# A change to a kernel

A Trainium2 kernel in Tile. Each change is traced through the code before it is run; then its result is given, and at the end why.

## The inputs

From the reference program:

~~~python
kernel_name = 'mk_macaron_d1_jaxref_r4_484ca6'
~~~

The reference program's inputs, by name, type and shape:

~~~text
L0_attn_x: float32 [32, 512, 256]
L0_attn_Wq: float32 [256, 256]
L0_attn_Wk: float32 [256, 256]
L0_attn_Wv: float32 [256, 256]
L0_attn_Wf: float32 [256, 256]
L0_attn_g_norm_w: float32 [64]
L0_attn_Wo: float32 [256, 256]
L0_ffn_m1: float32 [256, 64]
L0_ffn_m2: float32 [64, 16, 64]
L0_ffn_mb: float32 [16, 64]
L0_ffn_w1: float32 [256, 16, 64]
L0_ffn_w2: float32 [64, 16, 256]
L0_ffn_b2: float32 [256]
~~~

## The kernel

This version passes the check below. Parts that the changes do not touch are left out, as marked.

~~~python
from contextlib import ExitStack
import concourse.bass as bass
import concourse.tile as tile
from concourse import mybir
from concourse._compat import with_exitstack
F32 = mybir.dt.float32
F32R = mybir.dt.float32r
BF16 = mybir.dt.bfloat16
I32 = mybir.dt.int32
AF = mybir.ActivationFunctionType
ALU = mybir.AluOpType
AX = mybir.AxisListType
PSUM = bass.MemoryType.PSUM
P = 128
LN_EPS = 1e-5
NORM_EPS = 1e-5
ROUND = 1.5 * 2.0**14
ROUND2 = 1.5 * 2.0**24
BIG = 2.0**120
F_MAX = 2.0**36
E_MAX = 2.0**98
NLV = 7
SF = 0
SE = NLV + 1
NSLOT = NLV + 2
def _tables():
    import numpy as np
    i = np.arange(P)[:, None]
    t = np.arange(P)[None, :]
    cum = np.zeros((P, 4, P), np.float32)
    cum[:, 0] = i <= t
    cum[:, 1] = -1.0 * (i > t)
    cum[:, 2] = 1.0
    cum[:, 3] = -1.0
    fi, gi = i % 64, t % 64
    pick = np.where(fi == gi, 1.0, 0.0) - np.where(fi < gi, 1.0, 0.0)
    pick = np.where(fi == 63, np.where(gi == 63, 0.0, -1.0), pick)
    pick = np.where(i // 64 == t // 64, pick, 0.0) * BIG
    tri = np.zeros((P, NSLOT, P), np.float32)
    am = np.zeros((P, NLV + 1, P), np.float32)
    tri[:, SF] = i > t
    tri[:, SE] = i <= t
    am[:, 0] = (i == t) & (t % 2 == 0)
    for lv in range(1, NLV + 1):
        n = 1 << lv
        h = n // 2
        late = t % n >= h
        ref = t // n * n + (h if lv == 1 else h - 1)
        tri[:, lv] = np.where(late, (i > ref) & (i <= t), (i > t) & (i <= ref))
        am[:, lv] = late & (i // n == t // n) & ((i % n < h) | ((lv == 1) & (i == t)))
    return {
        "cum": cum,
        "causal": (i <= t).astype(np.float32),
        "pick": pick.astype(np.float32),
        "ident": np.eye(P, dtype=np.float32),
        "tri": tri,
        "am": am,
    }
def _late(ap, lv):
    names = "abc"[: len(ap.shape) - 1]
    outer = " ".join(names)
    h = 1 if lv == 0 else 1 << (lv - 1)
    v = ap.rearrange(f"{outer} (n u h) -> {outer} n u h", u=2, h=h)
    idx = tuple([slice(None)] * (len(names) + 1) + [0 if lv == 0 else 1])
    return v[idx]
@with_exitstack
def macaron_kernel(
    ctx: ExitStack,
    tc: tile.TileContext,
    x: bass.AP,
    wq: bass.AP,
    wk: bass.AP,
    wv: bass.AP,
    wf: bass.AP,
    g_norm_w: bass.AP,
    wo: bass.AP,
    m1: bass.AP,
    m2: bass.AP,
    mb: bass.AP,
    w1: bass.AP,
    w2: bass.AP,
    b2: bass.AP,
    cum_d: bass.AP,
    causal_d: bass.AP,
    pick_d: bass.AP,
    ident_d: bass.AP,
    tri_d: bass.AP,
    am_d: bass.AP,
    out: bass.AP,
):
    nc = tc.nc
    NB, T, DM = x.shape
    H, DK = 4, 64
    NP = H // 2
    NCH = T // P
    KC = DM // P
    D1, D2 = mb.shape
    FF = D1 * D2
    NFC = FF // P
    DL = m1.shape[1]
    TU = 2 * P
    NU = T // TU
    G = 512 // D2
    def bc(ap, axis, n):
        a = ap.unsqueeze(axis)
        shape = list(a.shape)
        shape[axis] = n
        return a.to_broadcast(shape)
    cp = ctx.enter_context(tc.tile_pool(name="const", bufs=1))
    fast = ctx.enter_context(ExitStack())
    def pool(stack, name, bufs=1, psum=False):
        if psum:
            return stack.enter_context(tc.tile_pool(name=name, bufs=bufs, space=PSUM))
        return stack.enter_context(tc.tile_pool(name=name, bufs=bufs))
    fp, sp, kp = (pool(fast, n) for n in ("ffn", "seq", "chunk"))
    ps_m, ps_f, ps_a, ps_s = (
        pool(fast, n, k, True) for n, k in (("ps_m", 2), ("ps_f", 2), ("ps_a", 3), ("ps_s", 1))
    )
    xs = {}
    def load_x(b):
        t = sp.tile([P, NCH, DM], F32, tag="x", name=f"x_{b}", bufs=4)
        nc.sync.dma_start(out=t, in_=x[b].rearrange("(c p) d -> p c d", p=P))
        xs[b] = t
    def split(name, shape, src_load, tag, pool, bufs=1):
        st = pool.tile(shape, F32, tag=tag, name=f"st_{name}", bufs=bufs)
        src_load(st)
        hl = cp.tile([shape[0], 2] + shape[1:], F32R, tag=name, name=f"{name}_hl")
        nc.scalar.copy(hl[:, 0], st)
        nc.vector.tensor_sub(hl[:, 1], st, hl[:, 0])
        return hl
    ident = cp.tile([P, P], F32, tag="ident", name="ident")
    nc.sync.dma_start(out=ident, in_=ident_d)
    load_x(0)
    m1_hl = split(
        "m1", [P, KC, 2, DL],
        lambda st: [
            nc.sync.dma_start(out=st[:, :, u, :], in_=m1.rearrange("(kc p) l -> p kc l", p=P))
            for u in range(2)
        ], "xT", fp, 3,
    )
    m2_st = fp.tile([P, FF], F32, tag="hT", name="m2_st", bufs=2)
    for u in range(2):
        nc.sync.dma_start(out=m2_st[u * DL : (u + 1) * DL], in_=m2.rearrange("l a b -> l (a b)"))
    m2_a = cp.tile([P, FF], F32R, tag="m2a", name="m2_a")
    nc.scalar.copy(m2_a, m2_st)
    m2_b = cp.tile([DL + 2, FF], F32R, tag="m2b", name="m2_b")
    nc.vector.tensor_sub(m2_b[0:DL], m2_st[0:DL], m2_a[0:DL])
    mb_st = fp.tile([DL + 2, FF], F32, tag="hT", name="mb_st", bufs=2)
    mb_hi = fp.tile([DL + 2, FF], F32R, tag="eqT", name="mb_hi", bufs=3)
    for r in range(2):
        nc.sync.dma_start(
            out=mb_st[DL + r : DL + r + 1], in_=mb.rearrange("a b -> (a b)").unsqueeze(0)
        )
    rows = slice(DL, DL + 2)
    nc.scalar.copy(mb_hi[rows], mb_st[rows])
    sel = cp.tile([DL + 2, 1], F32, tag="sel", name="sel")
    nc.sync.dma_start(out=sel[rows], in_=ident_d[1:3, 2:3])
    nc.vector.scalar_tensor_tensor(
        m2_b[rows], mb_st[rows], sel[rows], mb_hi[rows], ALU.mult, ALU.subtract
    )
    sgn = cp.tile([DL + 2, 1], F32, tag="sgn", name="sgn")
    nc.vector.tensor_scalar(sgn[rows], sel[rows], 2.0, -1.0, ALU.mult, ALU.add)
    nc.vector.tensor_scalar(m2_b[rows], m2_b[rows], sgn[rows], None, ALU.mult)
    pick_f = kp.tile([P, P], F32, tag="aw", name="pick_f", bufs=5)
    nc.scalar.dma_start(out=pick_f, in_=pick_d)
    pick = cp.tile([P, P], BF16, tag="pick", name="pick")
    nc.vector.tensor_copy(pick, pick_f)
    w1_hl = split(
        "w1", [P, KC, FF],
        lambda st: nc.scalar.dma_start(out=st, in_=w1.rearrange("(kc p) a b -> p kc (a b)", p=P)),
        "hT", fp, 2,
    )
    w2_v = w2.rearrange("b (c u) m -> u b c m", u=2)
    w2_hl = split(
        "w2", [P, NFC, DM],
        lambda st: [
            nc.scalar.dma_start(out=st[u * D2 : (u + 1) * D2], in_=w2_v[u]) for u in range(2)
        ], "hT", fp, 2,
    )
    hb2 = cp.tile([P, DM], F32, tag="hb2", name="hb2")
    nc.scalar.dma_start(out=hb2, in_=b2.unsqueeze(0).to_broadcast([P, DM]))
    nc.vector.tensor_scalar_mul(hb2, hb2, 0.5)
    def proj(w):
        return lambda st: nc.sync.dma_start(out=st, in_=w.rearrange("(kc p) e -> p kc e", p=P))
    wq_hl = split("wq", [P, KC, DM], proj(wq), "qT", sp)
    wk_hl = split("wk", [P, KC, DM], proj(wk), "kT", sp)
    def load_vf(st):
        nc.sync.dma_start(out=st[:, :, 0:DM], in_=wv.rearrange("(kc p) e -> p kc e", p=P))
        nc.sync.dma_start(out=st[:, :, DM:], in_=wf.rearrange("(kc p) e -> p kc e", p=P))
    wvf_hl = split("wvf", [P, KC, 2 * DM], load_vf, "v", sp)
    gw = cp.tile([P, 1], F32, tag="gw", name="gw")
    for u in range(2):
        nc.sync.dma_start(out=gw[u * DK : (u + 1) * DK], in_=g_norm_w.unsqueeze(1))
    def load_wo(st):
        nc.sync.dma_start(out=st, in_=wo.rearrange("(kc p) e -> p kc e", p=P))
        nc.vector.tensor_scalar(st, st, gw, None, ALU.mult)
    wo_hl = split("wo", [P, KC, DM], load_wo, "ktok", sp)
    cum_st = sp.tile([P, 4, P], F32, tag="L", name="cum_st")
    nc.sync.dma_start(out=cum_st, in_=cum_d)
    cum = cp.tile([P, 4, P], F32R, tag="cum", name="cum")
    nc.scalar.copy(cum, cum_st)
    causal = cp.tile([P, P], F32, tag="causal", name="causal")
    nc.sync.dma_start(out=causal, in_=causal_d)
    one = cp.tile([P, 1], F32, tag="one", name="one")
    nc.gpsimd.memset(one, 1.0)
    eighth = cp.tile([P, 2], F32, tag="eighth", name="eighth")
    nc.gpsimd.memset(eighth[:, 0:1], 0.125)
    nc.gpsimd.memset(eighth[:, 1:2], -0.125)
    nc.scalar.preload_act_table_set("natural_log_exp_and_others")
    run = cp.tile([P, 8], F32, tag="run", name="run")
    nc.gpsimd.memset(run, 0.0)
    eqs, lr2s = [], []
    for n in range(2):
        t = cp.tile([P, D1, D2], BF16, tag=f"eq{n}", name=f"eq{n}")
        nc.gpsimd.memset(t.rearrange("p g d -> p (g d)"), 1.0)
        eqs.append(t)
        t = cp.tile([DL + 2, TU], F32R, tag=f"lr2{n}", name=f"lr2{n}")
        nc.gpsimd.memset(t.bitcast(F32), 1.0)
        lr2s.append(t)
    st = ps_s.tile([P, 2, NP, 2, DK], F32, tag="st", name="st")
    nc.vector.memset(st.rearrange("p i a u m -> p (i a u m)"), 0.0)
    def inv_sqrt(pool, var, n, scale, eps, name):
        v = pool.tile([P, n], F32, tag="rs_v", name=f"rsv_{name}", bufs=2)
        nc.vector.tensor_scalar(v, var, scale, eps, ALU.mult, ALU.add)
        return newton(pool, v, n, name)
    def newton(pool, v, n, name):
        y = pool.tile([P, n], F32, tag="rs_y", name=f"rsy_{name}", bufs=2)
        a = pool.tile([P, n], F32, tag="rs_a", name=f"rsa_{name}", bufs=2)
        nc.scalar.activation(y, v, AF.Ln)
        nc.scalar.activation(y, y, AF.Exp, scale=-0.5)
        nc.vector.tensor_mul(a, y, y)
        nc.vector.scalar_tensor_tensor(a, a, -0.5, v, ALU.mult, ALU.mult)
        nc.vector.scalar_tensor_tensor(y, a, 1.5, y, ALU.add, ALU.mult)
        return y
    def norm(xt, pool, name):
        st = pool.tile([P, NCH, 6], F32, tag="ln_st", name=f"st_{name}", bufs=2)
        mv = pool.tile([P, NCH, 2], F32, tag="ln_mv", name=f"mv_{name}", bufs=2)
        for c in range(NCH):
            nc.vector.bn_stats(st[:, c, :], xt[:, c, :])
            nc.vector.bn_aggr(mv[:, c, :], st[:, c, :])
        return mv, inv_sqrt(pool, mv[:, :, 1], NCH, 1.0, LN_EPS, name)
    def norm_transposed(xt, mv, rstd, c0, hi, lo, psum, tag, name):
        pt = psum.tile([P, KC, 2, P], F32, tag=tag, name=f"pxT_{name}")
        for n in range(2):
            c = c0 + n
            xn = kp.tile([P, DM], F32, tag="xn", name=f"xn_{name}_{c}", bufs=2)
# ... lines 247 to 251 left out
        ptv = pt.rearrange("p k n t -> p k (n t)")
        nc.scalar.copy(hi, ptv)
        nc.vector.tensor_sub(lo, ptv, hi)
    def mm3(o, ws, xs_, first=True, last=True, **kw):
        n = len(ws)
        for i in range(n):
            (wh, wl), (xh, xl) = ws[i], xs_[i]
            for j, (a, b_) in enumerate(((wh, xh), (wh, xl), (wl, xh))):
                nc.tensor.matmul(
                    o, a, b_, start=(first and i == 0 and j == 0),
                    stop=(last and i == n - 1 and j == 2), **kw,
                )
    n_eq, n_lr = [0], [0]
    def ffn_a(unit):
        xt, name, u, lnorm = unit["x"], unit["name"], unit["u"], unit["norm"]
        if u == 0:
            lnorm.append(norm(xt, fp, name))
            yield 0
        mv, rstd = lnorm[0]
        c0 = u * 2
        nm = f"{name}_{u}"
        xT = fp.tile([P, 2, KC, TU], F32R, tag="xT", name=f"xT_{nm}", bufs=3)
        unit["xT"] = xT
        norm_transposed(xt, mv, rstd, c0, xT[:, 0], xT[:, 1], ps_m, "ps", nm)
        nc.gpsimd.tensor_add(xt[:, c0 : c0 + 2, :], xt[:, c0 : c0 + 2, :], bc(hb2, 1, 2))
        yield 440
        pl = ps_m.tile([P, TU], F32, tag="ps", name=f"pl_{nm}")
# ... lines 279 to 283 left out
        lr = fp.tile([P, TU], F32R, tag="lr", name=f"lr_{nm}", bufs=2)
# ... lines 285 to 290 left out
        eqT = fp.tile([P, NFC, TU], BF16, tag="eqT", name=f"eqT_{nm}", bufs=3)
        unit["eqT"] = eqT
        for n in range(2):
            eq = eqs[n_eq[0] % 2]
            n_eq[0] += 1
            for hf in range(FF // 512):
                pm = ps_m.tile([P, G, D2], F32, tag="ps", name=f"pm_{nm}_{n}_{hf}")
                pmf = pm.rearrange("p g d -> p (g d)")
                cols = slice(hf * 512, (hf + 1) * 512)
                tok = slice(n * P, (n + 1) * P)
                nc.tensor.matmul(pmf, lr[:, tok], m2_a[:, cols], start=True, stop=False)
                nc.tensor.matmul(pmf, lr2[:, tok], m2_b[:, cols], start=False, stop=True)
                mx = fp.tile([P, G], F32, tag="mx", name=f"mx_{nm}_{n}_{hf}", bufs=2)
                nc.vector.tensor_reduce(mx, pm, AX.X, ALU.max)
                nc.vector.tensor_tensor(
                    eq[:, hf * G : (hf + 1) * G, 0 : D2 - 1], pm[:, :, 0 : D2 - 1],
                    bc(mx, 2, D2 - 1), ALU.is_equal,
                )
                yield 432
            nc.sync.dma_start_transpose(
                out=eqT[:, :, n * P : (n + 1) * P], in_=eq.rearrange("p g d -> p (g d)")
            )
    def ffn_w1(unit):
        xT, eqT = unit["xT"], unit["eqT"]
        nm = f"{unit['name']}_{unit['u']}"
        hT = fp.tile([P, 2, NFC, TU], F32R, tag="hT", name=f"hT_{nm}", bufs=2)
        unit["hT"] = hT
        for f2 in range(0, NFC, 2):
            pd = ps_f.tile([P, 2, TU], F32, tag="ps", name=f"pd_{nm}_{f2}")
            for i in range(2):
                fc = f2 + i
                fcols = slice(fc * P, (fc + 1) * P)
                nc.tensor.matmul(pd[:, i, :], pick, eqT[:, fc, :], start=True, stop=False)
                mm3(
                    pd[:, i, :],
                    [(w1_hl[:, 0, kc, fcols], w1_hl[:, 1, kc, fcols]) for kc in range(KC)],
                    [(xT[:, 0, kc], xT[:, 1, kc]) for kc in range(KC)], first=False,
                )
            hi, lo = hT[:, 0, f2 : f2 + 2, :], hT[:, 1, f2 : f2 + 2, :]
            nc.scalar.activation(hi, pd, AF.Relu)
            nc.vector.scalar_tensor_tensor(lo, pd, 0.0, hi, ALU.max, ALU.subtract)
            yield 1530
    def ffn_w2(unit):
        xt, hT, c0 = unit["x"], unit["hT"], unit["u"] * 2
        nm = f"{unit['name']}_{unit['u']}"
        po = ps_f.tile([P, 2, DM], F32, tag="ps", name=f"po_{nm}")
# ... lines 337 to 343 left out
        nc.vector.scalar_tensor_tensor(
            xt[:, c0 : c0 + 2, :], po, 0.5, xt[:, c0 : c0 + 2, :], ALU.mult, ALU.add
        )
        if unit["last"]:
            b = unit["b"]
            nc.sync.dma_start(
                out=out[b].rearrange("(c p) d -> p c d", p=P)[:, c0 : c0 + 2, :],
                in_=xt[:, c0 : c0 + 2, :],
            )
    def project_out(xt, o, rs, name):
        o_v = o.rearrange("p c (h e) -> p (c h) e", e=DK)
        oT = sp.tile([P, 2, KC, T], F32R, tag="X", name=f"oT_{name}")
        for u in range(NU):
            hs = slice(u * 2 * H, (u + 1) * 2 * H)
            nc.vector.tensor_tensor(o_v[:, hs], o_v[:, hs], bc(rs[:, hs], 2, DK), ALU.mult)
            pt = ps_a.tile([P, KC, 2, P], F32, tag="ps", name=f"poT_{name}_{u}")
# ... lines 360 to 369 left out
        for u in range(NU):
            py = ps_a.tile([P, 2, DM], F32, tag="ps", name=f"py_{name}_{u}")
# ... lines 372 to 381 left out
    def attention(b):
# ... lines 383 to 385 left out
        X = sp.tile([P, 2, KC, T], F32R, tag="X", name=f"X_{b}")
# ... lines 387 to 392 left out
        kT = sp.tile([P, NP, T], F32, tag="kT", name=f"kT_{b}")
        qT = sp.tile([P, NP, T], F32, tag="qT", name=f"qT_{b}")
        v = sp.tile([P, NCH, DM], F32, tag="v", name=f"v_{b}")
        L = sp.tile([P, NCH, DM], F32, tag="L", name=f"L_{b}")
        sums = sp.tile([P, 8], F32, tag="sums", name=f"sums_{b}", bufs=2)
        n_sum = NCH
        def project(w_hl, is_q, pr):
            cols = slice(pr * P, (pr + 1) * P)
            pp = ps_a.tile([P, T], F32, tag="ps", name=f"pqk_{b}_{pr}_{is_q}")
# ... lines 402 to 405 left out
            sg = sp.tile([P, T], F32, tag="sg", name=f"sg_{b}_{pr}_{is_q}", bufs=1)
# ... lines 407 to 409 left out
            if is_q:
                nc.vector.scalar_tensor_tensor(
                    qT[:, pr, :], pp, DK**-0.5, sg, ALU.mult, ALU.mult
                )
            else:
                nc.vector.tensor_mul(kT[:, pr, :], pp, sg)
        for c in range(NCH):
            pvf = ps_a.tile([P, 2 * DM], F32, tag="ps", name=f"pvf_{b}_{c}")
# ... lines 418 to 422 left out
            nc.scalar.activation(
                L[:, c, :], pvf[:, DM:], AF.Exp, scale=-1.0, accum_out=sums[:, c : c + 1]
            )
            nc.scalar.copy(v[:, c, :], pvf[:, 0:DM])
            yield 1300
        for pr in range(NP):
            project(wk_hl, False, pr)
            yield 1300
        for pr in range(NP):
# ... lines 432 to 434 left out
        Lhl = sp.tile([P, 2, NCH, DM], F32R, tag="X", name=f"Lhl_{b}")
# ... lines 436 to 443 left out
        ktok = sp.tile([P, NCH, DM], F32, tag="ktok", name=f"ktok_{b}")
        for c2 in range(0, NCH, 2):
            pk = ps_a.tile([P, 2, DM], F32, tag="ps", name=f"pk_{b}_{c2}")
# ... lines 447 to 454 left out
        ep = sp.tile([P, NCH, DM], F32, tag="ep", name=f"ep_{b}")
        sd = sp.tile([P, NCH, DM], F32, tag="sd", name=f"sd_{b}")
# ... lines 457 to 459 left out
        ):
            pc = ps_a.tile([P, 2, DM], F32, tag="ps", name=f"pc_{b}_{len(terms[0])}")
# ... lines 462 to 469 left out
            hl = sp.tile([P, 2, 2, DM], F32, tag="t1", name=f"hl_{b}_{len(terms[0])}")
# ... lines 471 to 473 left out
            for d, sign in ((e, -0.125), (g, 0.125)):
                t = sp.tile([P, 2, DM], F32, tag="sg", name=f"el_{b}_{len(terms[0])}_{sign}")
# ... lines 476 to 485 left out
        o = sp.tile([P, NCH, DM], F32, tag="t1", name=f"o_{b}")
        lsum = sp.tile([P, NCH, H], F32, tag="lsum", name=f"lsum_{b}", bufs=2)
        sts = [None]
        for c in range(NCH - 1):
# ... lines 490 to 498 left out
            t = kp.tile([P, 2, NP, P], F32, tag="sts", name=f"sts_{b}_{c}", bufs=2)
# ... lines 500 to 502 left out
        def block(c):
# ... lines 504 to 520 left out
            def token_pairs(k_, q_, name):
                res = []
                for u in range(2):
                    r = slice(u * DK, (u + 1) * DK)
                    pp = ps_a.tile([P, NP, P], F32, tag="ps", name=f"p{name}_{nm}_{u}")
# ... lines 526 to 529 left out
                    m = kp.tile([P, NP, P], F32, tag="aw", name=f"{name}_{nm}_{u}", bufs=5)
# ... lines 531 to 534 left out
            psd = ps_a.tile([P, NP, P], F32, tag="ps", name=f"psd_{nm}")
            for pr in range(NP):
                nc.tensor.transpose(psd[:, pr, :], sd[:, c, pr * P : (pr + 1) * P], ident)
            sdT = kp.tile([P, NP, P], F32, tag="sdT", name=f"sdT_{nm}", bufs=2)
            nc.scalar.copy(sdT, psd)
            yield 1090
            px = ps_a.tile([P, DM], F32, tag="ps", name=f"px_{nm}")
            by_pairs(px, a, sd, qT[:, :, tok], 0)
            p = kp.tile([P, H, DK], F32, tag="p", name=f"p_{nm}", bufs=2)
            pf = p.rearrange("p h m -> p (h m)")
            nc.vector.tensor_mul(pf, px, ep[:, c, :])
            nmx = kp.tile([P, H], F32, tag="nmx", name=f"nmx_{nm}", bufs=2)
# ... lines 547 to 554 left out
            ppT = ps_a.tile([P, NP, P], F32, tag="ps", name=f"ppT_{nm}")
            for pr in range(NP):
                nc.tensor.transpose(ppT[:, pr, :], pf[:, pr * P : (pr + 1) * P], ident)
            pT = kp.tile([P, NP, P], F32, tag="pT", name=f"pT_{nm}", bufs=2)
# ... lines 559 to 562 left out
            po = ps_a.tile([P, DM], F32, tag="ps", name=f"poa_{nm}")
# ... lines 564 to 566 left out
        live = [block(c) for c in range(NCH)]
        order = [live[0]]
# ... lines 569 to 579 left out
        sq = sp.tile([P, NCH, DM], F32, tag="ep", name=f"sq_{b}")
        nc.gpsimd.tensor_mul(sq, o, o)
        ss = sp.tile([P, NCH * H], F32, tag="ss", name=f"ss_{b}", bufs=2)
# ... lines 583 to 586 left out
        l2 = sp.tile([P, NCH * H], F32, tag="l2", name=f"l2_{b}", bufs=2)
# ... lines 588 to 592 left out
    def attention_any(xt):
        mv, rstd = norm(xt, sp, "any")
        X = sp.tile([P, 2, KC, T], F32R, tag="X", name="X")
        for u in range(NU):
            tok = slice(u * TU, (u + 1) * TU)
            norm_transposed(
                xt, mv, rstd, 2 * u, X[:, 0, :, tok], X[:, 1, :, tok], ps_a, "ps", f"any{u}"
            )
        kT = sp.tile([P, NP, T], F32, tag="kT", name="kT")
        for pr in range(NP):
            cols = slice(pr * P, (pr + 1) * P)
            for w_hl in (wq_hl, wk_hl):
                pp = ps_a.tile([P, 512], F32, tag="ps", name="pqk")
# ... lines 606 to 609 left out
                sg = sp.tile([P, T], F32, tag="sg", name="sg")
                nc.scalar.activation(sg, pp, AF.Exp, scale=-1.0)
                nc.vector.tensor_scalar_add(sg, sg, 1.0)
                nc.vector.reciprocal(sg, sg)
                if w_hl is wk_hl:
                    nc.vector.tensor_mul(kT[:, pr, :], pp, sg)
                    continue
                for u in range(2):
                    r = slice(u * DK, (u + 1) * DK)
# ... lines 619 to 623 left out
        v = sp.tile([P, NCH, DM], F32, tag="v", name="v")
        g8 = sp.tile([P, NCH, DM], F32, tag="g8", name="g8")
        s = sp.tile([P, NCH, DM], F32, tag="s", name="s")
        for c in range(NCH):
            pvf = ps_a.tile([P, 512], F32, tag="ps", name="pvf")
# ... lines 629 to 639 left out
        nc.scalar.activation(s, g8, AF.Exp, scale=0.125)
        nc.vector.tensor_scalar(s, s, -1.0, 1.0, ALU.mult, ALU.add)
        sT = sp.tile([P, NP, T], F32, tag="sT", name=f"sT", bufs=1)
        k = sp.tile([P, NCH, DM], F32, tag="k", name=f"k", bufs=1)
        for pr in range(NP):
            pt = ps_a.tile([P, 512], F32, tag="ps", name=f"psT_{pr}")
# ... lines 646 to 650 left out
        for c2 in range(0, NCH - 1, 2):
            pk = ps_a.tile([P, 2, DM], F32, tag="ps", name=f"pk_{c2}")
# ... lines 653 to 659 left out
        o = sp.tile([P, NCH, DM], F32, tag="o", name=f"o", bufs=1)
        hk = hv = None
        for c in range(NCH):
            tok = slice(c * P, (c + 1) * P)
            first_c, last_c = c == 0, c == NCH - 1
            nm = c
            d = kp.tile([P, NSLOT * DM + P], F32, tag="d", name=f"d_{nm}", bufs=1)
            for s0 in range(0, NSLOT, 2):
                pd = ps_a.tile([P, 512], F32, tag="ps", name=f"pdl_{nm}_{s0}")
                n = min(2, NSLOT - s0)
                for i in range(n):
                    nc.tensor.matmul(
                        pd[:, i * DM : (i + 1) * DM], tri[:, s0 + i, :], g8[:, c, :],
                        start=True, stop=True,
                    )
                w = n * DM
                if n == 1:
                    for h in range(H):
                        u, pr = h % 2, h // 2
                        nc.tensor.matmul(
                            pd[u * DK : (u + 1) * DK, w + pr * DK : w + (pr + 1) * DK],
                            ones, g8[:, c, h * DK : (h + 1) * DK], start=True, stop=True,
                        )
                    w += P
# ... lines 684 to 688 left out
            dT = kp.tile([P, NP, NLV + 1, P], F32, tag="dT", name=f"dT_{nm}", bufs=1)
            for pr in range(NP):
                for hf in range(2):
                    pd = ps_a.tile([P, 512], F32, tag="ps", name=f"pdT_{nm}_{pr}_{hf}")
                    nc.tensor.matmul(
                        pd, g8[:, c, pr * P : (pr + 1) * P],
                        tri[:, 1 + 4 * hf : 5 + 4 * hf, :].rearrange("p s t -> p (s t)"),
                        start=True, stop=True,
                    )
                    nc.scalar.activation(
# ... lines 699 to 701 left out
            sd = kp.tile([P, NLV + 1, DM], F32, tag="sd", name=f"sd_{nm}", bufs=1)
            nc.gpsimd.tensor_mul(sd, dd[:, 0 : NLV + 1, :], bc(s[:, c, :], 1, NLV + 1))
            sdT = kp.tile([P, NP, NLV, P], F32, tag="sdT", name=f"sdT_{nm}", bufs=1)
            nc.gpsimd.tensor_mul(sdT, dT[:, :, 0:NLV, :], bc(sT[:, :, tok], 2, NLV))
            pa = ps_a.tile([P, H, P], F32, tag="ps", name=f"pa_{nm}")
            for pr in range(NP):
                nc.tensor.matmul(
                    pa[:, 2 * pr : 2 * pr + 2, :], kT[:, pr, tok], q_bd[:, pr, c, :, :],
                    start=True, stop=True,
                )
            for l0 in range(0, NLV + 1, 2):
                a = kp.tile([P, 2, H, P], F32, tag="a", name=f"a_{nm}_{l0}", bufs=2)
# ... lines 714 to 716 left out
                px = ps_a.tile([P, 2, DM], F32, tag="ps", name=f"px_{nm}_{l0}")
                for h in range(H):
                    hc = slice(h * DK, (h + 1) * DK)
                    if l0 == 0:
                        nc.tensor.matmul(
                            px[:, 0, hc], a[:, 0, h, :], s[:, c, hc], start=True, stop=False
                        )
                        nc.tensor.matmul(
                            px[:, 0, hc], a[:, 1, h, :], sd[:, 1, hc], start=False, stop=True
                        )
                        if not first_c:
                            nc.tensor.matmul(
                                px[:, 1, hc], q_bd[:, h // 2, c, h % 2, :], hk[:, h // 2, :],
                                start=True, stop=True,
                            )
                    else:
                        for i in range(2):
                            nc.tensor.matmul(
                                px[:, i, hc], a[:, i, h, :], sd[:, l0 + i, hc],
                                start=True, stop=True,
                            )
                if l0 == 0:
                    nc.scalar.copy(dd[:, 1, :], px[:, 0, :])
                    if not first_c:
                        nc.vector.tensor_mul(dd[:, SE, :], dd[:, SE, :], px[:, 1, :])
                else:
                    nc.vector.tensor_mul(dd[:, l0 : l0 + 2, :], dd[:, l0 : l0 + 2, :], px)
            n = 3 if first_c else 4
            nc.gpsimd.tensor_add(dd[:, 1 : 1 + n, :], dd[:, 1 : 1 + n, :], dd[:, 5 : 5 + n, :])
            nc.gpsimd.tensor_add(dd[:, 1:3, :], dd[:, 1:3, :], dd[:, 3:5, :])
            p = kp.tile([P, H, DK], F32, tag="p", name=f"p_{nm}", bufs=2)
            pf = p.rearrange("p h m -> p (h m)")
            nc.gpsimd.tensor_add(pf, dd[:, 1, :], dd[:, 2, :])
            mx = kp.tile([P, H], F32, tag="amx", name=f"amx_{nm}", bufs=2)
            nc.vector.tensor_reduce(mx, p, AX.X, ALU.max)
            nc.vector.tensor_tensor(p, p, bc(mx, 2, DK), ALU.subtract)
            nc.scalar.activation(pf, pf, AF.Exp)
            sm = kp.tile([P, H], F32, tag="asm", name=f"asm_{nm}", bufs=2)
            nc.vector.tensor_reduce(sm, p, AX.X, ALU.add)
            nc.vector.reciprocal(sm, sm)
            nc.vector.tensor_tensor(p, p, bc(sm, 2, DK), ALU.mult)
            ppT = ps_a.tile([P, NP, P], F32, tag="ps", name=f"ppT_{nm}")
            for pr in range(NP):
                nc.tensor.transpose(ppT[:, pr, :], pf[:, pr * P : (pr + 1) * P], ident)
            pT = kp.tile([P, NP, P], F32, tag="pT", name=f"pT_{nm}", bufs=1)
            nc.scalar.copy(pT, ppT)
            end = kp.tile([P, NP], F32, tag="end", name=f"end_{nm}", bufs=2)
            nc.vector.tensor_copy(end, dT[:, :, NLV, P - 1])
            nc.vector.tensor_mul(dT[:, :, 1:, :], dT[:, :, 1:, :], bc(pT, 2, NLV))
            pat = p_at[c % 2]
            for l0 in range(0, NLV + 1, 4):
                pw = ps_r.tile([P, H, 4, P // 2], F32, tag="pw", name=f"pw_{nm}_{l0}")
                for lv in range(l0, l0 + 4):
                    h_lv = 1 if lv == 0 else 1 << (lv - 1)
                    for pr in range(NP):
                        for u in range(2):
                            r = slice(u * DK, (u + 1) * DK)
                            lhsT = sT[r, pr, tok] if lv == 0 else sdT[r, pr, lv - 1, :]
                            rhs = dT[r, pr, lv - 1, :] if lv > 1 else pT[r, pr, :]
                            nc.tensor.matmul(
                                pw[:, 2 * u + pr, lv - l0, :].rearrange(
                                    "p (n h) -> p n h", h=h_lv
                                ),
                                lhsT, _late(rhs, lv), start=True, stop=True,
                            )
                    nc.vector.copy_predicated(
# ... lines 783 to 786 left out
            po = ps_a.tile([P, DM], F32, tag="ps", name=f"poa_{nm}")
            for pr in range(NP):
                if not first_c:
                    nc.tensor.matmul(
                        po[:, pr * P : (pr + 1) * P], dT[:, pr, NLV, :], hv[:, pr, :],
                        start=True, stop=False,
                    )
                for u in range(2):
                    hc = slice((2 * pr + u) * DK, (2 * pr + u + 1) * DK)
                    nc.tensor.matmul(
                        po[:, hc], pat[:, 2 * u + pr, :], v[:, c, hc],
                        start=first_c, stop=(first_c or u == 1),
                    )
            nc.scalar.copy(o[:, c, :], po)
            if not last_c:
                pu = ps_a.tile([P, 4, DK], F32, tag="ps", name=f"pu_{nm}")
                for h in range(H):
                    hc = slice(h * DK, (h + 1) * DK)
                    r = slice((h % 2) * DK, (h % 2 + 1) * DK)
                    nc.tensor.matmul(
                        pu[r, h // 2, :], k[:, c, hc], sd[:, SF, hc], start=True, stop=True
                    )
                    nc.tensor.matmul(
                        pu[r, 2 + h // 2, :], sd[:, SF, hc], v[:, c, hc], start=True, stop=True
                    )
                hk_n = kp.tile([P, NP, DK], F32, tag="hk", name=f"hk_{nm}", bufs=2)
                hv_n = hv_bd[c % len(hv_bd)]
                if first_c:
                    nc.vector.tensor_copy(hk_n, pu[:, 0:2, :])
                else:
                    nc.vector.tensor_mul(hk_n, hk, d_end.rearrange("p (a m) -> p a m", a=NP))
                    nc.vector.tensor_add(hk_n, hk_n, pu[:, 0:2, :])
                for u in range(2):
                    r = slice(u * DK, (u + 1) * DK)
                    if first_c:
                        nc.vector.tensor_copy(hv_n[r, :, r], pu[r, 2:4, :])
                        continue
                    for pr in range(NP):
                        nc.vector.scalar_tensor_tensor(
                            hv_n[r, pr, r], hv[r, pr, r], end[r, pr : pr + 1],
                            pu[r, 2 + pr, :], ALU.mult, ALU.add,
                        )
                hk, hv = hk_n, hv_n
        ss = sp.tile([P, NCH * H], F32, tag="ss", name="ss")
        sq = sp.tile([P, NCH, DM], F32, tag="s", name="sq")
        nc.gpsimd.tensor_mul(sq, o, o)
        nc.vector.tensor_reduce(
            ss, sq.rearrange("p c (h e) -> p (c h) e", e=DK), AX.X, ALU.add
        )
        for _ in project_out(xt, o, inv_sqrt(sp, ss, NCH * H, 1.0 / DK, NORM_EPS, "o"), "any"):
            pass
    def units(name, b, last):
        lnorm = []
        return [
            {"x": xs[b], "b": b, "name": f"{name}{b}", "u": u, "norm": lnorm, "last": last}
            for u in range(NU)
        ]
    def chain(*gens):
        for g in gens:
            yield from g
    def merge(*streams):
        live = [[0.0, total, g] for total, g in streams if total]
        while live:
            s_ = min(live, key=lambda z: z[0] / z[1])
            r_ = next(s_[2], None)
            if r_ is None:
                live.remove(s_)
            else:
                s_[0] += r_ + 1.0
    A_COST = 440 + 650 + 4 * 432
    B_COST = 4 * 1530 + 2 * 2620
    ATT_COST = 36000
    pend = []
    def ffn_b(unit):
        g1 = ffn_w1(unit)
        g2 = ffn_w2(pend.pop(0)) if pend else iter(())
        for i in range(4):
            yield next(g1)
            if i % 2 == 1:
                r_ = next(g2, None)
                if r_ is not None:
                    yield r_
        for r_ in chain(g1, g2):
            yield r_
        pend.append(unit)
    def flush_b():
        while pend:
            yield from ffn_w2(pend.pop(0))
    def run_a(us):
        for u in us:
            yield from ffn_a(u)
    def run_b(us, flush):
        for u in us:
            yield from ffn_b(u)
        if flush:
            yield from flush_b()
    def ffn_stream(parts):
        for ub, ua in parts:
            live = []
            if ub:
                live.append([0.0, B_COST * len(ub), run_b(ub, False)])
            if ua:
                live.append([0.0, A_COST * len(ua), run_a(ua)])
            while live:
                s_ = min(live, key=lambda z: z[0] / z[1])
                r_ = next(s_[2], None)
                if r_ is None:
                    live.remove(s_)
                else:
                    s_[0] += r_ + 1.0
                    yield r_
    if NB > 1:
        load_x(1)
    fu = {0: units("f", 0, False)}
    for _ in run_a(fu[0]):
        pass
    if NB > 1:
        fu[1] = units("f", 1, False)
    for _ in ffn_stream([(fu[0], fu.get(1))]):
        pass
    for _ in flush_b():
        pass
    for b in range(NB):
        parts = []
        n = 0
        gu = units("g", b - 1, True) if b > 0 else None
        if b + 2 < NB:
            load_x(b + 2)
            fu[b + 2] = units("f", b + 2, False)
        parts.append((fu.get(b + 1), gu))
        parts.append((gu, fu.get(b + 2)))
        cost = sum(B_COST * len(u or ()) + A_COST * len(a or ()) for u, a in parts)
        merge((ATT_COST, attention(b)), (cost, ffn_stream(parts)))
        if pend and not pend[0]["last"]:
            for _ in flush_b():
                pass
    for _ in flush_b():
        pass
    gu = units("g", NB - 1, True)
    for _ in run_a(gu):
        pass
    for _ in run_b(gu, True):
        pass
    over = sp.tile([P, 8], F32, tag="sums", name="over", bufs=2)
    nc.vector.tensor_scalar(over[:, 0:NCH], run[:, 0:NCH], F_MAX, None, ALU.is_gt)
    nc.vector.tensor_scalar(over[:, NCH:], run[:, NCH:], E_MAX, None, ALU.is_gt)
    any_ = cp.tile([P, 1], F32, tag="any", name="any_")
    nc.vector.tensor_reduce(any_, over, AX.X, ALU.add)
    pn = ps_a.tile([1, 1], F32, tag="ps", name="pn")
    nc.tensor.matmul(pn, any_, one, start=True, stop=True)
    again = cp.tile([1, 1], I32, tag="again", name="again")
    nc.vector.tensor_copy(again, pn)
    fast.close()
    redo = nc.values_load(
        again[0:1, 0:1], min_val=0, max_val=8 * P
    )
    with tc.If(redo > 0), ExitStack() as slow:
        rp = pool(slow, "redo")
        tri = rp.tile([P, NSLOT, P], F32, tag="tri", name="tri")
        nc.sync.dma_start(out=tri, in_=tri_d)
        am = rp.tile([P, NLV + 1, P], F32, tag="am", name="am")
        nc.sync.dma_start(out=am, in_=am_d)
        ones = rp.tile([P, DK], F32, tag="ones", name="ones")
        nc.gpsimd.memset(ones, 1.0)
        q_bd = rp.tile([P, NP, NCH, 2, P], F32, tag="qbd", name="q_bd")
        nc.gpsimd.memset(q_bd.rearrange("p a c u t -> p (a c u t)"), 0.0)
        p_at, hv_bd = [], []
        for n in range(2):
            t = rp.tile([P, H, P], F32, tag=f"pat{n}", name=f"p_at{n}")
            nc.gpsimd.memset(t.rearrange("p h t -> p (h t)"), 0.0)
            p_at.append(t)
        for n in range(3):
            t = rp.tile([P, NP, P], F32, tag=f"hvbd{n}", name=f"hv_bd{n}")
            nc.gpsimd.memset(t.rearrange("p h t -> p (h t)"), 0.0)
            hv_bd.append(t)
        with tc.For_i(0, NB) as b:
            xt = rp.tile([P, NCH, DM], F32, tag="x", name="x_any")
            def rows_of(ap):
                return ap[bass.ds(b, 1)].rearrange("o (c p) d -> p (o c) d", p=P)
            nc.sync.dma_start(out=xt, in_=rows_of(x))
            def ffn_any(name):
                nonlocal fp, kp, ps_m, ps_f
                lnorm = []
                with ExitStack() as stack:
                    fp, kp = pool(stack, f"{name}_f"), pool(stack, f"{name}_k")
                    ps_m, ps_f = (pool(stack, f"{name}_{i}", 2, True) for i in "mf")
                    for u in range(NU):
                        unit = {"x": xt, "name": name, "u": u, "norm": lnorm, "last": False}
                        for g in (ffn_a(unit), ffn_w1(unit), ffn_w2(unit)):
                            for _ in g:
                                pass
            ffn_any("any_f")
            with ExitStack() as stack:
                sp, kp = pool(stack, "any_s"), pool(stack, "any_c")
                ps_a, ps_r = pool(stack, "any_a", 3, True), pool(stack, "any_r", 1, True)
                attention_any(xt)
            ffn_any("any_g")
            nc.sync.dma_start(out=rows_of(out), in_=xt)
_INS = [
    "L0_attn_x", "L0_attn_Wq", "L0_attn_Wk", "L0_attn_Wv", "L0_attn_Wf", "L0_attn_g_norm_w",
    "L0_attn_Wo", "L0_ffn_m1", "L0_ffn_m2", "L0_ffn_mb", "L0_ffn_w1", "L0_ffn_w2", "L0_ffn_b2",
]
def kernel(**inputs):
    import numpy as np
    import concourse.bacc as bacc
    from concourse.bass_utils import run_bass_kernel_spmd
    nc = bacc.Bacc("TRN2", target_bir_lowering=False, num_devices=1)
    arrays, args = {}, []
    named = [(name, inputs[name]) for name in _INS] + list(_tables().items())
    for name, a in named:
        a = np.ascontiguousarray(a)
        arrays[f"in_{name}_dram"] = a
        dt = mybir.dt.from_np(a.dtype)
        args.append(nc.dram_tensor(f"in_{name}_dram", a.shape, dt, kind="ExternalInput").ap())
    shape = arrays["in_L0_attn_x_dram"].shape
    args.append(nc.dram_tensor("out_0_dram", shape, F32, kind="ExternalOutput").ap())
    with tile.TileContext(nc) as tc:
        macaron_kernel(tc, *args)
    r = run_bass_kernel_spmd(nc, [arrays], core_ids=[0])
    return r.results[0]["out_0_dram"]
~~~

## The check

Each version is built for the chip and then run in the instruction-level simulator with its race detector on. The run must end, and the outputs must be finite and agree with the reference within bounds. A version can fail by a data race, a semaphore race, a deadlock, NaN or inf, wrong values, a read of memory that it has not written, or a refusal by the build. The simulator fills memory that was never written with NaN and refuses most reads of bytes that still belong to an earlier tile. Tile gives a tile its slot at its first write; tiles of one tag take their slots in the order in which the code first writes them, while other ready work may be reordered; a deadlock over slots is found when the kernel is built.

## Change 1, to the kernel above

~~~diff
--- before.py
+++ after.py
@@ -63,6 +63,170 @@
     v = ap.rearrange(f"{outer} (n u h) -> {outer} n u h", u=2, h=h)
     idx = tuple([slice(None)] * (len(names) + 1) + [0 if lv == 0 else 1])
     return v[idx]
+class _Engine:
+    def __init__(self, plan, name, real):
+        self.plan, self.name, self.real = plan, name, real
+    def __getattr__(self, method):
+        def record(*args, **kw):
+            self.plan.record(self.name, method, getattr(self.real, method), args, kw)
+        return record
+class Plan:
+    LATENCY = 70.0
+    DMA_LATENCY = 2000.0
+    def __init__(self, nc):
+        self.ops = []
+        self.preds = []
+        self.rank = []
+        self.touched = {}
+        self.users = {}
+        self.heads = {}
+        self.slots = {}
+        self.at = None
+        for name in ("tensor", "vector", "scalar", "gpsimd", "sync"):
+            setattr(self, name, _Engine(self, name, getattr(nc, name)))
+    @staticmethod
+    def free_range(ap):
+        dims = list(ap.ap)
+        row = dims[0][0]
+        first = ap.offset % row if row else ap.offset
+        return first, first + sum(abs(s) * (n - 1) for s, n in dims[1:])
+    @staticmethod
+    def width(ap):
+        n = 1
+        for k in list(ap.shape)[1:]:
+            n *= k
+        return n
+    def cost(self, engine, method, out, ins, kw, accum):
+        if engine == "sync":
+            return 60.0
+        if method in ("memset", "preload_act_table_set"):
+            return 200.0
+        n = max(self.width(a) for a in [out, *ins] if a is not None)
+        in_psum = any(a.space == PSUM for a in [out, *ins])
+        ptrs = sum(self.width(a) == 1 for a in ins) + accum
+        if engine == "tensor":
+            k = self.width(out)
+            if method == "transpose":
+                return 110.0
+            if out.dtype == F32 and ins[0].dtype == F32:
+                if list(out.shape)[0] > 64:
+                    return max(212.0, k * 4 / 2.4 + 5)
+                return k * 4 / 4.8 + 25
+            return max(100.0 if ins[0].dtype == F32R else 56.0, k / 2.4 + 2.5)
+        if engine == "vector":
+            if method in ("tensor_copy", "tensor_scalar", "tensor_scalar_mul") and not in_psum:
+                return n / 1.92 + 50 + 50 * ptrs
+            return n / 0.96 + 68
+        if engine == "scalar":
+            return n / 1.2 + (51 if in_psum else 93) + 93 * ptrs
+        if method == "tensor_scalar":
+            return n * 0.85 + 100
+        return n * 2.1 + 90
+    def record(self, engine, method, call, args, kw):
+        i = len(self.ops)
+        is_ap = lambda a: isinstance(a, bass.AP)
+        aps = [a for a in args if is_ap(a)] + [a for k, a in kw.items() if k != "out" and is_ap(a)]
+        outs, ins = [], []
+        if "out" in kw:
+            outs.append(kw["out"])
+            ins = aps
+        elif aps:
+            outs.append(aps[0])
+            ins = aps[1:]
+        accum = kw.get("accum_out")
+        if accum is not None:
+            outs.append(accum)
+            ins = [a for a in ins if a is not accum]
+        preds = set()
+        for ap, writes in [(a, False) for a in ins] + [(a, True) for a in outs]:
+            if ap.space not in (PSUM, bass.MemoryType.SB):
+                continue
+            t = ap.tensor.name
+            lo, hi = (0, 1 << 30) if ap.space == PSUM else self.free_range(ap)
+            if t not in self.touched:
+                self.touched[t] = []
+                self.users[t] = set()
+                meta = ap.tensor
+                self.heads[t] = []
+                self.slots.setdefault((meta.tag, meta.tag_meta.bufs), []).append(t)
+            n_preds = len(preds)
+            kept = []
+            for lo2, hi2, w2, j in self.touched[t]:
+                if (writes or w2) and lo <= hi2 and lo2 <= hi:
+                    preds.add(j)
+                    if writes and lo <= lo2 and hi2 <= hi:
+                        continue
+                kept.append((lo2, hi2, w2, j))
+            if len(preds) == n_preds:
+                self.heads[t].append(i)
+            kept.append((lo, hi, writes, i))
+            self.touched[t] = kept
+            self.users[t].add(i)
+        preds.discard(i)
+        dur = self.cost(engine, method, outs[0] if outs else None, ins, kw, accum is not None)
+        self.ops.append((engine, call, args, kw, dur))
+        self.preds.append(preds)
+        self.rank.append(i)
+    def order(self):
+        import heapq
+        n = len(self.ops)
+        for (_, bufs), tiles in self.slots.items():
+            for old, new in zip(tiles, tiles[bufs:]):
+                for i in self.heads[new]:
+                    self.preds[i] |= self.users[old] - {i}
+        succ = [[] for _ in range(n)]
+        left = [len(p) for p in self.preds]
+        for i, p in enumerate(self.preds):
+            for j in p:
+                succ[j].append(i)
+        names = ["tensor", "vector", "scalar", "gpsimd", "sync"]
+        idx = {e: k for k, e in enumerate(names)}
+        clock = [0.0] * len(names)
+        avail = [[] for _ in names]
+        future = [[] for _ in names]
+        ready = [0.0] * n
+        start = [0.0] * n
+        for i in range(n):
+            if not left[i]:
+                heapq.heappush(future[idx[self.ops[i][0]]], (0.0, self.rank[i], i))
+        done = 0
+        while done < n:
+            best, at = None, None
+            for k in range(len(names)):
+                if avail[k]:
+                    s = clock[k]
+                elif future[k]:
+                    s = max(clock[k], future[k][0][0])
+                else:
+                    continue
+                if at is None or s < at:
+                    best, at = k, s
+            if best is None:
+                stuck = [i for i in range(n) if left[i]]
+                raise ValueError(f"no order: {[self.ops[i][2][:1] for i in stuck[:3]]}")
+            k = best
+            while future[k] and future[k][0][0] <= at:
+                _, r, i = heapq.heappop(future[k])
+                heapq.heappush(avail[k], (r, i))
+            _, i = heapq.heappop(avail[k])
+            start[i] = at
+            dur = self.ops[i][4]
+            clock[k] = at + dur
+            end = at + dur + (self.DMA_LATENCY if k == 4 else 0)
+            for j in succ[i]:
+                kj = idx[self.ops[j][0]]
+                ready[j] = max(ready[j], end + (0.0 if kj == k and k != 4 else self.LATENCY))
+                left[j] -= 1
+                if not left[j]:
+                    heapq.heappush(future[kj], (ready[j], self.rank[j], j))
+            done += 1
+        self.start = start
+        return sorted(range(n), key=lambda i: (start[i], i))
+    def issue(self, tc):
+        with tc.manual_schedule():
+            for i in self.order():
+                _, call, args, kw, _ = self.ops[i]
+                call(*args, **kw)
 @with_exitstack
 def macaron_kernel(
     ctx: ExitStack,
@@ -88,7 +252,7 @@
     am_d: bass.AP,
     out: bass.AP,
 ):
-    nc = tc.nc
+    nc = plan = Plan(tc.nc)
     NB, T, DM = x.shape
     H, DK = 4, 64
     NP = H // 2
@@ -936,6 +1100,8 @@
     nc.tensor.matmul(pn, any_, one, start=True, stop=True)
     again = cp.tile([1, 1], I32, tag="again", name="again")
     nc.vector.tensor_copy(again, pn)
+    plan.issue(tc)
+    nc = tc.nc
     fast.close()
     redo = nc.values_load(
         again[0:1, 0:1], min_val=0, max_val=8 * P
~~~

### Trace

1. The diff, in order.
   - `_Engine` turns each `nc.<engine>.<method>` call into a record and returns `None`.
   - `Plan` holds operations, predecessors, per-tensor ranges (`touched`), users, heads and slot lists. `cost` only estimates durations.
   - `record` adds hazards over SBUF and PSUM operands. `order` adds slot edges and runs a list schedule. `issue` replays calls under `tc.manual_schedule()`.
   - `nc = plan = Plan(tc.nc)` redirects the fast path.
   - `plan.issue(tc)` and `nc = tc.nc` stand before `fast.close()`. Shapes, tiles and tags are unchanged.

2. Does every fast-path instruction reach the device before the branch? The last recorded call is `nc.vector.tensor_copy(again, pn)`. `plan.issue(tc)` replays it, then `nc` is rebound, and `values_load` goes to the real object. The nested functions close over the variable `nc`, so `ffn_a` called from `ffn_any` then uses the real engines. The pools close after the replay. A tile obtains its slot at its first write, so calling `tile()` while recording does not fix an address.

3. Are operands classified correctly? `nc.scalar.copy(hl[:, 0], st)` gives `outs=[hl]`, `ins=[st]`. For `dma_start(out=t, in_=...)` the `out` key is the output and `in_` the input. For `activation(L..., pvf..., accum_out=sums...)`, L and sums are outputs and pvf the input. `tensor_scalar(st, st, gw, None, ...)` includes gw. `tensor_scalar(..., F_MAX, ...)` drops a plain number. A matmul output is a write, so a later accumulating matmul follows the earlier one. These forms close, given that tiles are `bass.AP` values; the kernel calls AP methods such as `rearrange` and `unsqueeze` directly on them.

4. Can the range test miss an overlap? For SBUF, `ap.offset % row` discards the partition and `sum(abs(s) * (n - 1))` gives the last element. The `m2_st` DMAs on rows 0-63 and 64-127 both have range 0..FF-1, so they are ordered needlessly. The two DMAs of `m1_hl` use interleaved u ranges inside each kc; intervals overlap except at the ends, again only adding an edge. The `xt[:, c0:c0+2, :]` halves are disjoint for c0=0 and 2. `lr2` is bitcast between two 4-byte types, so its units agree. The approximation errs toward extra edges.

5. Does dropping entries lose a hazard? An entry is skipped from `kept` only after `preds.add(j)` and only if the new write covers its interval. Operation j precedes i, and anything later that conflicts with j's interval also conflicts with i's write. A read never removes a writer, and several readers stay listed until a covering write. The chain is transitive.

6. PSUM: every access has range `(0, 1 << 30)`. For a `pm` tile the first matmul is the head, the second depends on it, the reduce on the second, and `is_equal` on the matmul write. For the persistent `st` tile, every write is ordered with every earlier read and write. Matmuls from another tile may now fall between two matmuls of a group. Can their `first_mm` clear its bits? The Trainium skill's PSUM page confines that clear to one bank and the written quadrants; live PSUM tiles occupy different banks, so the group survives. Reads on ScalarE and VectorE have no edge between them in the plan, but the framework's own bank tracking still orders engine pairs on replay.

7. Slots, bufs=2, such as `hT`: tiles 0, 1, 2, 3. Heads of 2 receive all users of 0; heads of 3 receive all users of 1. Can tile 3 begin before tile 2? Yes, if 1 ends early, but each residue chain has at most one live tile, so live tiles never exceed 2. With `ps_a` at 3 and `aw` at 5 the same holds. The last tile of a list follows its predecessor by bufs. For bufs=1, `tiles[1:]` makes every successor wait for its predecessor.

8. Is every initial access of a new tile a head? `len(preds) == n_preds` also holds when a same-tile predecessor was already added through another operand. That adds an extra head behind a real one, not a missing head. An access that found a predecessor in the tile follows an earlier head transitively. No early write escapes.

9. The key is `(meta.tag, meta.tag_meta.bufs)`. `ps_m` and `ps_f` both use tag `ps` with bufs 2. If `tag` is the plain string, their lists merge. Does that under-constrain? The merged list allows two live tiles in total, hence at most two in either pool. The same applies to `rs_y` in different pools. The merge is stricter than the real limit.

10. Can that strictness form a cycle? In `ffn_b`, `po` may stay live across a yield while `pd` tiles are first touched. If `po` is index k, a tile at k+2 waits for all users of `po`, some recorded later. Those users need `hT` of the pending unit, `w2_hl`, and that unit's `xt`; the new `pd` belongs to another unit. No return edge is printed. For `rs_y`, with attention norm, g(b-1), f(b+2) and attention output as entries, the output waits for g(b-1), which does not depend on attention(b). The lines of `ffn_w2` and parts of `attention` are left out and are not guessed at.

11. Does replay order respect predecessors? An operation enters `future` only when `left[j]` is 0, with ready time at least the predecessor's end. Durations are positive, so starts increase along each edge and sorting by start is topological. `preload_act_table_set` has no operands and returns 200 from `cost` before `max`. Its movement changes no data.

12. Is the cost model a correctness dependency? DMA time does not replace semaphores: replay goes through the normal calls, so the framework sees real accesses and creates waits. DMAs on `scalar` lack the 2000 latency in the estimate, only mistiming the plan. The DMA page of the Trainium skill requires waiting for the completion semaphore, and that remains generated from accesses. Transposes all remain on sync, so no second transpose stream appears. The tail's output DMAs read `xt` after its recorded update, and the slow path is traced after replay.

13. Weighing: no missing hazard or slot edge was found. Remaining exposure is a builder attribute such as `MemoryType.SB` or `tag_meta.bufs`, and a cycle from merged tags through unseen lines. The riskiest new access is the first write of a recycled tile in changed order; `self.preds[i] |= self.users[old] - {i}` closes it. The forecast is a pass.

Verdict before the run: it passes the check (chance of passing: 77 in 100).

### Result

The version passed the check.

## Why change 1 passed

A near version deadlocked:

~~~text
DeadlockException: Deadlock detected!
Tile mv_f2_288 (needed by I-7142, InstBNStatsAggregate from kernel.py::223) is waiting for a slot of tag 'ln_mv' of pool 'ffn' (bufs=2); all of that tag's slots are held by mv_f0_119, mv_f1_156.
If the tiles on a line above must be live at the same time, raise bufs= for their tag or give some of them another tag.
  line 1163, in kernel: with tile.TileContext(nc) as tc:
~~~

From that version to this one:

~~~diff
--- before.py
+++ after.py
@@ -80,4 +80,5 @@
         self.touched = {}
         self.users = {}
+        self.heads = {}
         self.slots = {}
         self.at = None
@@ -147,5 +148,7 @@
                 self.users[t] = set()
                 meta = ap.tensor
-                self.slots.setdefault((meta.tag, meta.tag_meta.bufs), []).append((t, i))
+                self.heads[t] = []
+                self.slots.setdefault((meta.tag, meta.tag_meta.bufs), []).append(t)
+            n_preds = len(preds)
             kept = []
             for lo2, hi2, w2, j in self.touched[t]:
@@ -155,4 +158,6 @@
                         continue
                 kept.append((lo2, hi2, w2, j))
+            if len(preds) == n_preds:
+                self.heads[t].append(i)
             kept.append((lo, hi, writes, i))
             self.touched[t] = kept
@@ -167,6 +172,7 @@
         n = len(self.ops)
         for (_, bufs), tiles in self.slots.items():
-            for (old, _), (_, i) in zip(tiles, tiles[bufs:]):
-                self.preds[i] |= self.users[old] - {i}
+            for old, new in zip(tiles, tiles[bufs:]):
+                for i in self.heads[new]:
+                    self.preds[i] |= self.users[old] - {i}
         succ = [[] for _ in range(n)]
         left = [len(p) for p in self.preds]
~~~

The weakest place is a new tile whose first touches do not depend on each other. `norm` shows it: `nc.vector.bn_aggr(mv[:, c, :], st[:, c, :])` writes a separate range of `mv` for each `c`, so `free_range` finds no overlap and no edge joins these writes.

The near version stored one `(t, i)` per tile and put the edges from `self.users[old]` on that recorded access alone. A later `bn_aggr` could then be placed ahead of the first one, before the old tile's last use. Under `tc.manual_schedule()` it would wait for a slot whose remaining users stood behind it. The message fits: `mv_f2_288`, needed by `InstBNStatsAggregate`, waits while `mv_f0_119` and `mv_f1_156` hold both `ln_mv` slots. That I-7142 is one of the later `c` writes is likely; the message does not say.

This version records every access that adds no predecessor within the tile: `if len(preds) == n_preds:` followed by `self.heads[t].append(i)`. It then gives each head `self.preds[i] |= self.users[old] - {i}`. Any other access follows a head through hazard edges. The deciding rule comes from the code, together with the message: whichever write of a new tile is issued first, it must come after all users of the tile it replaces.

The trace in hindsight. The forecast was right. Step 8 decided it, "An access that found a predecessor in the tile follows an earlier head transitively", and step 7 supplied the slot chains. Neither named the case that failed nearby, the separate `bn_aggr` writes of `mv`. Steps 9 and 10 rest on a guess that `meta.tag` is a plain string shared between pools, and step 10 also on left-out lines of `ffn_w2` and `attention`. The pass settles, for these inputs, step 13's doubts: the attributes used exist and no cycle arose. It does not show whether the tags merge, and it settles nothing about a chip.

To carry over. When a change fixes the issue order itself and models slot reuse with edges, check that every independent first access of a reused tile waits for all users of the tile it replaces. Tiles filled in disjoint slices are the case to trace.
